# A change to a kernel

A Trainium2 kernel in Tile. Each change is traced through the code before it is run; then its result is given, and at the end why.

## The inputs

From the reference program:

~~~python
kernel_name = 'mk_conv_preact_d2_conv_nchw48_bc757a'
def setup_inputs(seed: int = 0):
    np.random.seed(seed)
    _w = jnp.asarray
    def _rec_inputs():
        import jax
        import jax.numpy as jnp
        _gk = jax.random.key(seed)
        x = -0.0004039 + 1 * jax.random.normal(jax.random.fold_in(_gk, 1), (32, 48, 64, 128), jnp.float32)
        return x
    x = _rec_inputs()
    def _L0_conv_setup():
        import jax, jax.numpy as jnp
        import numpy as np
        B, C, H, W = (32, 48, 64, 128)
        K = 5
        def _conv1d(x, w, b):
            y = jax.lax.conv_general_dilated(x, w, window_strides=(1,), padding=[(2, 2)], dimension_numbers=('NCH', 'OIH', 'NCH'))
            return y + b[None, :, None]
        key = jax.random.key(seed)
        ks = jax.random.split(key, 7)
        s = 0.02
        return {'x': jax.random.normal(ks[0], (B, C, H, W), dtype=jnp.float32), 'down_w': jax.random.normal(ks[1], (C, C, K), dtype=jnp.float32) * s, 'down_b': jax.random.normal(ks[2], (C,), dtype=jnp.float32) * s, 'right_w': jax.random.normal(ks[3], (C, C, K), dtype=jnp.float32) * s, 'right_b': jax.random.normal(ks[4], (C,), dtype=jnp.float32) * s, 'left_w': jax.random.normal(ks[5], (C, C, K), dtype=jnp.float32) * s, 'left_b': jax.random.normal(ks[6], (C,), dtype=jnp.float32) * s}
    _L0_conv_all = _L0_conv_setup()
    _L0_conv_in = {k: v for k, v in _L0_conv_all.items() if k in ('down_w', 'down_b', 'right_w', 'right_b', 'left_w', 'left_b', )}
    del _L0_conv_all
    def _L1_conv_setup():
        import jax, jax.numpy as jnp
        import numpy as np
        B, C, H, W = (32, 48, 64, 128)
        K = 5
        def _conv1d(x, w, b):
            y = jax.lax.conv_general_dilated(x, w, window_strides=(1,), padding=[(2, 2)], dimension_numbers=('NCH', 'OIH', 'NCH'))
            return y + b[None, :, None]
        key = jax.random.key(seed)
        ks = jax.random.split(key, 7)
        s = 0.02
        return {'x': jax.random.normal(ks[0], (B, C, H, W), dtype=jnp.float32), 'down_w': jax.random.normal(ks[1], (C, C, K), dtype=jnp.float32) * s, 'down_b': jax.random.normal(ks[2], (C,), dtype=jnp.float32) * s, 'right_w': jax.random.normal(ks[3], (C, C, K), dtype=jnp.float32) * s, 'right_b': jax.random.normal(ks[4], (C,), dtype=jnp.float32) * s, 'left_w': jax.random.normal(ks[5], (C, C, K), dtype=jnp.float32) * s, 'left_b': jax.random.normal(ks[6], (C,), dtype=jnp.float32) * s}
    _L1_conv_all = _L1_conv_setup()
    _L1_conv_in = {k: v for k, v in _L1_conv_all.items() if k in ('down_w', 'down_b', 'right_w', 'right_b', 'left_w', 'left_b', )}
    del _L1_conv_all
    return {
        "x": x,
        "L0_conv_down_w": _L0_conv_in["down_w"],
        "L0_conv_down_b": _L0_conv_in["down_b"],
        "L0_conv_right_w": _L0_conv_in["right_w"],
        "L0_conv_right_b": _L0_conv_in["right_b"],
        "L0_conv_left_w": _L0_conv_in["left_w"],
        "L0_conv_left_b": _L0_conv_in["left_b"],
        "L1_conv_down_w": _L1_conv_in["down_w"],
        "L1_conv_down_b": _L1_conv_in["down_b"],
        "L1_conv_right_w": _L1_conv_in["right_w"],
        "L1_conv_right_b": _L1_conv_in["right_b"],
        "L1_conv_left_w": _L1_conv_in["left_w"],
        "L1_conv_left_b": _L1_conv_in["left_b"],
    }
~~~

## The kernel

This version passes the check below. Parts that the changes do not touch are left out, as marked.

~~~python
from contextlib import ExitStack
import concourse.bass as bass
import concourse.tile as tile
from concourse import mybir
from concourse._compat import with_exitstack
F32 = mybir.dt.float32
AF = mybir.ActivationFunctionType
ALU = mybir.AluOpType
C = 48
ODD = 64
P = ODD + C
TAPS = 5
GROUPS = 16
GN_EPS = 1e-5
SIDES = (slice(0, C), slice(ODD, ODD + C))
GB = 8
E8 = 8
FULL = 128
NG = E8 * C // FULL
NQ = 4
LOAD = 16
DOWN, RIGHT, LEFT = range(3)
PIECES = (
    (0, 0, 48, 0, 0),
    (1, 0, 48, 0, 48),
    (2, 0, 32, 0, 96),
    (2, 32, 48, 1, 0),
    (3, 0, 48, 1, 16),
# ... lines 29 to 48 left out
    runs = []
    for e, c0, c1, i, p0 in PIECES:
# ... lines 51 to 56 left out
        at, to, n = mine[0]
# ... lines 58 to 66 left out
PHASES = (
# ... lines 68 to 80 left out
JOINED = (8, 9)
# ... lines 82 to 91 left out
):
    nc = tc.nc
    B, _, H, W = x.shape
    NK = W // E8
    NH = H // E8
    KQ = NK // NQ
    WQ = W // NQ
    N = NK * GB
    RUN = KQ * GB
    LINE = E8 * RUN
    UNIT = NH * LINE
    SLOT = 2 * NG * UNIT
    HALF = H // 2
    NGRP = B // GB
    BN = 512
    CHANNEL = H * W * GB
    PAD = 1024
    WEIGHTS = NG * NG * FULL
    PR = C * H // FULL
    NBN = PR * W // BN
# ... lines 112 to 114 left out
    stat_pool = ctx.enter_context(tc.tile_pool(name="stat", bufs=1))
    dram = ctx.enter_context(tc.tile_pool(name="dram", bufs=1, space=bass.MemoryType.DRAM))
    ps_step = ctx.enter_context(
        tc.tile_pool(name="ps_step", bufs=1, space=bass.MemoryType.PSUM)
    )
    ps_rows = ctx.enter_context(
        tc.tile_pool(name="ps_rows", bufs=1, space=bass.MemoryType.PSUM)
    )
    ps_stat = ctx.enter_context(
        tc.tile_pool(name="ps_stat", bufs=1, space=bass.MemoryType.PSUM)
    )
    def const(shape, name):
        return cpool.tile(shape, F32, tag=name, name=name)
    arena = const([FULL, 3 * SLOT + 4 * UNIT], "arena")
    slot = [arena[:, i * SLOT : (i + 1) * SLOT] for i in range(3)]
    stage = arena[:, 3 * SLOT :].rearrange("p (i n) -> p i n", i=4)
    early = const([FULL, 3 * WEIGHTS + NG * N + BN], "early")
# ... lines 132 to 138 left out
    mask_x = const([FULL, FULL], "mask_x")
    maskp = const([FULL, NG, FULL], "maskp")
# ... lines 141 to 145 left out
    junk = early[:, 3 * WEIGHTS + NG * N :]
# ... lines 147 to 151 left out
    source = [
# ... lines 153 to 164 left out
    taps = [
        [dram.tile([C, TAPS, C], F32, tag=f"taps{i}{j}", name=f"taps{i}{j}") for j in range(3)]
        for i in range(2)
    ]
    spill = [
        dram.tile([2 * NG, FULL, UNIT], F32, tag=f"spill{i}", name=f"spill{i}")
        for i in range(4)
    ]
    HELD = (2, 1, 0)
    held = {
        (j, half): dram.tile([NG, FULL, UNIT], F32, tag=f"held{j}{half}", name=f"held{j}{half}")
        for j in HELD
        for half in range(2)
    }
    def by_row(t, e, h0, h1):
        t = t.rearrange("c (i q a e n) -> e a c i q n", i=E8, q=NQ, a=NH, e=E8)[e, h0 // E8]
        t = t[:, h0 % E8 : h0 % E8 + h1 - h0]
        return t.rearrange("c i q n -> c (i q) n")
    def whole_row(t, e, h0, h1):
        t = t.rearrange("c (i a e n) -> e a c i n", i=E8, a=NH, e=E8)[e, h0 // E8]
        return t[:, h0 % E8 : h0 % E8 + h1 - h0]
    def x_by_row(t, e, h0, h1):
        t = t.rearrange("(i q) c (a e n) -> e a c i q n", i=E8, a=NH, e=E8)[e, h0 // E8]
# ... lines 188 to 198 stand in the diff
        t = t[q].rearrange("a (i c) (e n) -> e c (a i) n", i=E8, e=E8)
        return t[e, :, h0:h1]
    def by_unit(t, o, j):
        at = [(o * FULL, 0, FULL)]
        if o == NG - 1:
            at = [(6 * C, 0, 2 * C), (5 * C + C // 3, 2 * C, FULL)]
        t = t[j].rearrange("a m n -> m a n")
        return [(t[r : r + p1 - p0], p0, p1) for r, p0, p1 in at]
    def by_line(t):
        return t.rearrange("p (a n) -> p a n", a=NH)
    def x_put(t, r):
        t = t.rearrange("(i q) c (a n) -> i (c a) q n", i=E8, a=NH)[r % E8]
        return t.rearrange("(p r) q n -> r p q n", r=PR // E8)[r // E8]
    def by_col(t, e, j):
        return t.rearrange("c (i q n) -> i q c n", i=E8, q=NQ)[e, j]
    def part_of_rows(t, e, j):
        return t.rearrange("c (i m q n) -> i q c m n", i=E8, q=NQ, n=RUN)[e, j]
    def dma(dst, src, queue=None):
        (queue or nc.sync).dma_start(dst, src)
# ... lines 218 to 235 left out
    coeffs = {}
# ... lines 237 to 244 left out
        for c0, c1, i, p0, at, to, n in WEIGHT_RUNS:
# ... lines 246 to 264 left out
        for e, c0, c1, o, p0 in PIECES:
# ... lines 266 to 268 left out
    def make_masks():
        blocks(mask_x.rearrange("p (g n) -> p g n", g=GROUPS), E8)
        each = mask_in[:, 0]
        blocks(each.rearrange("p (g n) -> p g n", g=GROUPS), C // GROUPS)
        for e, c0, c1, o, p0 in PIECES:
            nc.gpsimd.tensor_copy(maskp[:, o, p0 : p0 + c1 - c0], each[:, c0:c1])
# ... lines 275 to 283 left out
    def stat_tile(shape, name, key):
        return stat_pool.tile(shape, F32, tag=name, name=f"{name}_{key}")
# ... lines 286 to 289 left out
        key = f"r{pair}"
        mv = stat_tile([FULL, NG, 2, GB, 2], "mv_r", key)
        for s, one in enumerate(stats):
            yield from one(mv[:, :, s], slack)
        mv = mv.rearrange("p o s b t -> p o (s b) t")
        mean_p, var_p = mv[:, :, :, 0], mv[:, :, :, 1]
        ps = ps_stat.tile([FULL, 2 * NG + 2, n], F32, tag="ps_stat", name=f"ps_{key}")
        mean, var = ps[:, 2 : 2 + NG], ps[:, 2 + NG :]
# ... lines 298 to 304 left out
        dev, mean_s, var_s, std = (
            half.rearrange("p (g b) -> p g b", g=NG)
            for t in (stats[1].sum, stats[1].dev2)
            for half in t.rearrange("p (t i) q -> t p (i q)", t=2)
        )
# ... lines 310 to 321 left out
        for _ in range(slack):
# ... lines 323 to 333 left out
        for _ in range(slack):
            yield
        scale, offset = (
            stat_pool.tile([FULL, NG, n], F32, tag=f"{t}{key}", name=f"{t}{key}")
            for t in ("scale", "offset")
        )
# ... lines 340 to 350 left out
    def scaling(key, layer, g, averages, slack=0):
        yield from averages(key, slack)
        mean_p, var_p = averages.result
# ... lines 354 to 356 left out
        ps = ps_stat.tile([FULL, 2 + 2 * NG, GB], F32, tag="ps_stat", name=f"ps_{key}")
        both = ps[:, 2:].rearrange("p (o t) b -> p o t b", t=2)
        var, mean = both[:, :, 0], both[:, :, 1]
# ... lines 360 to 366 left out
        scale, offset = (
            stat_pool.tile(
                [FULL, NG, GB], F32, tag=f"{t}{layer}{g % 2}", name=f"{t}{layer}{g}"
            )
            for t in ("scale", "offset")
        )
        coeffs[layer, g] = scale, offset
        dev = spare[:, 0:1]
        if not slack:
            far = ps[:, 1:2]
# ... lines 377 to 384 left out
            r0 = small("std")
# ... lines 386 to 399 left out
        pool.tensor_tensor(dev, dev, var_p, ALU.add)
        yield
        for _ in range(slack):
# ... lines 403 to 405 left out
        var_s = small("var")
        nc.vector.tensor_scalar(var_s, var, GN_EPS, None, ALU.add)
        nc.vector.tensor_copy(mean_s, mean)
        std = small("std")
        nc.scalar.activation(std, var_s, AF.Sqrt)
        yield
        yield
        for _ in range(slack):
            yield
        r0 = std
        nc.vector.reciprocal(r0, std)
        t0 = spare
        pool.tensor_tensor(t0, var_s, r0, ALU.mult)
        pool.tensor_tensor(t0, t0, r0, ALU.mult)
        yield
        pool.tensor_scalar(t0, t0, -0.5, 1.5, ALU.mult, ALU.add)
# ... lines 422 to 427 stand in the diff
            self.mv = stat_tile([FULL, 1, GB, 2], "mv_x", key)
            if nv:
                self.st = stat_tile([FULL, nv, NBN * 6], "bn", key)
            if nv < GB:
                self.sum, self.neg, self.dev2 = (
                    stat_tile([FULL, GB, NBN], f"{n}_x", key)[:, nv:] for n in ("sum", "neg", "dev2")
                )
        def take(self, i, nat, b):
            for n in range(nat.shape[-1] // BN):
                at = slice(6 * (i + n), 6 * (i + n + 1))
                nc.vector.bn_stats(self.st[:, b, at], nat[:, b, n * BN : (n + 1) * BN])
        def aggregate(self, b):
            nc.vector.bn_aggr(self.mv[:, 0, b], self.st[:, b])
        def take_others(self, i, nat):
            k = nat.shape[-1] // BN
            for square in (False, True):
                for b in range(self.nv, GB):
                    for n in range(k):
                        at = b - self.nv, slice(i + n, i + n + 1)
                        piece = nat[:, b, n * BN : (n + 1) * BN]
                        if square:
                            nc.scalar.activation(
                                junk,
                                piece,
                                AF.Square,
                                bias=self.neg[:, at[0], at[1]],
                                accum_out=self.dev2[:, at[0], at[1]],
                            )
                        else:
                            nc.scalar.activation(
                                junk,
                                piece,
                                AF.Identity,
                                accum_out=self.sum[:, at[0], at[1]],
                            )
                if not square:
                    at = slice(i, i + k)
                    nc.scalar.mul(self.neg[:, :, at], self.sum[:, :, at], -1.0 / BN)
        def __call__(self, key, slack):
            mv = self.mv
            pool = nc.gpsimd if slack else nc.vector
            yield
            if self.nv < GB:
                n = GB - self.nv
                mean = stat_tile([FULL, GB], "mean_x", key)[:, 0:n]
                nc.vector.tensor_reduce(mean, self.sum, mybir.AxisListType.X, ALU.add)
                nc.vector.tensor_scalar(mean, mean, 1.0 / (NBN * BN), None, ALU.mult)
                nc.vector.tensor_copy(mv[:, 0, self.nv :, 0], mean)
                yield
                dev = self.neg
                pool.tensor_tensor(
                    dev, dev, mean.unsqueeze(2).to_broadcast([FULL, n, NBN]), ALU.add
                )
                pool.tensor_tensor(dev, dev, dev, ALU.mult)
                yield
                pool.tensor_scalar(self.dev2, self.dev2, 1.0 / BN, None, ALU.mult)
                pool.tensor_tensor(dev, dev, self.dev2, ALU.add)
                for _ in range(slack):
                    yield
                var = stat_tile([FULL, GB], "var_x", key)[:, 0:n]
                nc.vector.tensor_reduce(var, dev, mybir.AxisListType.X, ALU.add)
# ... lines 489 to 494 stand in the diff
        def take(self, j, g, nat, b):
            view = nat.rearrange("p (n b) -> p b n", b=GB)
            nc.vector.bn_stats(self.st[:, g * GB + b, 6 * j : 6 * (j + 1)], view[:, b])
        def __call__(self, mv, slack):
            for g in range(NG):
                for b in range(GB):
                    nc.vector.bn_aggr(mv[:, g, b], self.st[:, g * GB + b])
                yield
    class ResultStatsA:
        def __init__(self, key):
            self.key = key
            self.sum, self.neg, self.dev2 = (
                stat_tile([FULL, NG * GB, NQ], n, key) for n in ("sum", "neg", "dev2")
            )
        def take(self, j, g, nat):
            n = UNIT // GB
            view = nat.rearrange("p (n b) -> p b n", b=GB)
            at = slice(g * GB, (g + 1) * GB)
            for b in range(GB):
                i = g * GB + b
                nc.scalar.activation(
                    junk[:, 0:n], view[:, b], AF.Identity, accum_out=self.sum[:, i, j : j + 1]
                )
            nc.scalar.mul(self.neg[:, at, j], self.sum[:, at, j], -1.0 / n)
            for b in range(GB):
                i = g * GB + b
                nc.scalar.activation(
                    junk[:, 0:n],
                    view[:, b],
                    AF.Square,
                    bias=self.neg[:, i, j : j + 1],
                    accum_out=self.dev2[:, i, j : j + 1],
                )
        def __call__(self, mv, slack):
            n = UNIT // GB
            pool = nc.gpsimd
            mean, var = mv[:, :, :, 0], mv[:, :, :, 1]
            sums = stat_tile([FULL, 2, NG, GB], "sums_r", self.key)
            flat = sums[:, 0].rearrange("p g b -> p (g b)")
# ... lines 534 to 537 left out
            dev = self.neg
# ... lines 539 to 547 left out
            flat = sums[:, 1].rearrange("p g b -> p (g b)")
            nc.vector.tensor_reduce(flat, dev, mybir.AxisListType.X, ALU.add)
            nc.vector.tensor_scalar(var, sums[:, 1], 1.0 / NQ, None, ALU.mult)
            yield
    def flat(b):
        return x[b].rearrange("c h w -> (c h w)").rearrange("(p m) -> p m", p=FULL)
    def take_in(g, r0, nat):
        n = nat.shape[-1] // W
        src = x[g * GB : (g + 1) * GB].rearrange("b c h w -> b (c h w)")
        src = src.rearrange("b (p m) -> p b m", p=FULL)
        dma(nat, src[:, :, r0 * W : (r0 + n) * W])
    def permute(nat, r0, perm, engines):
        rows = perm.shape[-1] // (W * GB)
        src = nat.rearrange("p b (r q k e) -> p r q e k b", q=NQ, k=KQ, e=E8)
        dst = perm.rearrange("p (r q e k b) -> p r q e k b", r=rows, q=NQ, e=E8, b=GB)
        for i in range(rows * NQ):
            r, q = divmod(i, NQ)
            eng = engines[i * len(engines) // (rows * NQ)]
            copy = eng.copy if eng is nc.scalar else eng.tensor_copy
            copy(dst[:, r, q], src[:, r0 + r, q])
    def put_out(g, r, perm):
# ... lines 569 to 578 stand in the diff
        first = k
        while first in JOINED:
            first -= 1
        since = k - first
        turned = (since + 1) // 2 % 2 if h < HALF else since % 2
        c = h % HALF // E8
        return HALF // E8 - 1 - c if turned else c
    def rows_at(k, h0, h1):
        places = sorted(place(k, h) for h in range(h0, h1, E8))
        at = places[0] * E8 + h0 % E8
        assert h0 // HALF == (h1 - 1) // HALF and places[-1] - places[0] == len(places) - 1
        return row_views(k)[h0 // HALF][:, :, at : at + h1 - h0]
    def row(k, h):
        return rows_at(k, h, h + 1)[:, :, 0]
    def move_rows(k, h0, h1, to_dram):
        _, layer, g = PHASES[k]
        t = (ups if to_dram else source)[layer][g]
        for h in range(h0, h1, E8):
            end = min(h1, h + E8)
            view = rows_at(k, h, end)
            for o in range(NG):
                for e, c0, c1, p0 in pieces(o):
                    here = view[p0 : p0 + c1 - c0, o]
                    if to_dram and (layer, g) in WHOLE:
                        dma(whole_row(t, e, h, end)[c0:c1], here)
                        continue
                    here = here.rearrange("p h (q n) -> p (h q) n", q=NQ)
# ... lines 606 to 612 stand in the diff
        if turned:
            for h in range(h0, h1, E8):
                take_rows(k, h, h + E8, o)
            return
        view = rows_at(k, h0, h1)
        for e, c0, c1, p0 in pieces(o):
            here = view[p0 : p0 + c1 - c0, o]
            for q in range(NQ):
                dma(
                    here[:, :, q * RUN : (q + 1) * RUN],
                    by_quarter(source[layer][g], e, h0, h1, q)[c0:c1],
                )
    def scale_rows(k, h0, h1, groups=range(NG)):
        _, layer, g = PHASES[k]
        scale, offset = coeffs[layer, g]
        view = rows_at(k, h0, h1).rearrange("p o h (k b) -> p o b (h k)", b=GB)
        for o in groups:
            for b in range(GB):
                args = view[:, o, b], scale[:, o, b : b + 1], offset[:, o, b : b + 1]
                nc.scalar.activation(
                    args[0], args[0], AF.Identity, bias=args[2], scale=args[1]
                )
    def scale_at_once(k, h0, h1, eng, o0=0, o1=NG):
        _, layer, g = PHASES[k]
        view = rows_at(k, h0, h1)[:, o0:o1]
        view = view.rearrange("p o h (k b) -> p o (h k) b", b=GB)
        for t, op in zip(coeffs[layer, g], (ALU.mult, ALU.add)):
            t = t[:, o0:o1].unsqueeze(2).to_broadcast([FULL, o1 - o0, (h1 - h0) * NK, GB])
            eng.tensor_tensor(view, view, t, op)
# ... lines 642 to 644 left out
    def load_unit(k, j, i):
        _, layer, pair = PHASES[k]
# ... lines 647 to 649 left out
        for e, c0, c1, p0 in pieces(o):
            here = unit[p0 : p0 + c1 - c0]
# ... lines 652 to 655 left out
    def spill_unit(k, i, back):
        _, layer, pair = PHASES[k]
        o, half = UNITS[i]
        here, there = quarter(k, 0)[:, half, o], spill[2 * layer + pair][i]
# ... lines 660 to 664 left out
        _, layer, pair = PHASES[k]
# ... lines 666 to 677 left out
    def add_residual(k, j, i, nat, eng=nc.gpsimd):
# ... lines 679 to 682 left out
        _, layer, pair = PHASES[k]
        o, half = UNITS[i]
        for there, p0, p1 in by_unit(source[1][2 * pair + half], o, j):
# ... lines 686 to 692 left out
        src = by_image(quarter(k, j)[:, half, o])
# ... lines 694 to 703 left out
        for n, (e, c0, c1, p0) in enumerate(pieces(o)):
# ... lines 705 to 712 left out
        src = held[j, half].rearrange("o p (a b n) -> (o p a) b n", a=NH, b=GB)
        for n, c0, c1, g, p0 in PIECES:
# ... lines 715 to 717 left out
    def step(key, weights, b_at, src, inp, dst, whole, part, turn=lambda t: t):
        ps = [
            ps_step.tile([FULL, 2 * N], F32, tag=f"step{o}", name=f"step{o}_{key}")
            for o in range(NG)
        ]
# ... lines 723 to 746 left out
        _, layer, g = PHASES[k]
# ... lines 748 to 766 left out
        _, layer, g = PHASES[ku]
# ... lines 768 to 790 left out
        _, layer, pair = PHASES[k]
# ... lines 792 to 811 left out
    def scans(k):
        if PHASES[k][0] == "rows":
# ... lines 814 to 816 left out
            end = last.rearrange("p (o n) -> p o n", o=NG)
# ... lines 818 to 830 left out
    def at(t, fn, *args):
        agenda.append((t, len(agenda), fn, args))
    def spread(t, gen, every):
        def go(t):
            if next(gen, "end") != "end":
                at(t + every, go, t + every)
                agenda.sort(key=lambda a: a[:2])
        at(t, go, t)
    def plan_input(g, times, work, lag, nats, perms):
        stats = InputStats(f"x{g}", 0)
        rows = nats[0].shape[-1] // W
        ahead, pieces_of = len(nats), rows * W // BN
        per = rows * W * GB // perms[0].shape[-1]
        for j, t in enumerate(times):
            nat = nats[j % ahead]
            if g > 1:
                at(t - 5.5, take_in, g, rows * j, nat)
            for i in range(per):
                perm, r = perms[i % len(perms)], i * rows // per
                at(t + i * work / per, permute, nat, r, perm, [nc.gpsimd])
                at(t + i * work / per + 4, put_out, g, rows * j + r, perm)
            at(t + lag, stats.take_others, pieces_of * j, nat)
            if g == 1 and j + ahead < len(times):
                at(t + 7, take_in, g, rows * (j + ahead), nat)
        t += work + lag + (0, 2, 4, 4)[g]
        spread(t, scaling(f"x{g}", 0, g, stats, 0), 1)
    def plan_rows(k, t0, prev):
        layer = PHASES[k][1]
        down, up = (2 if k in JOINED else 1), (2 if k + 1 in JOINED else 1)
        t_up = t0 + down * (H - 1)
        if k == 1:
            ahead, scaled = (-34, -18, -3, 12), (-12, -2, 17, 33)
        elif prev == "cols":
            ahead, scaled = (-28, -12, 4, 20), (-13, 3, 19, 35)
        else:
            ahead, scaled = (-54, -43, 0, 11), (-22, -8, 16, 30)
            if not PHASES[k][1]:
                ahead, scaled = (-36, -26, 0, 11), (-18, -8, 16, 30)
        if k in JOINED:
            for i in range(H // E8):
                h, t = i * E8, t0 + 2 * i * E8
                for o in range(NG):
                    at(t - 34 + 2 * o, take_rows, k, h, h + E8, o)
                at(t - 17, scale_rows, k, h, h + E8)
        elif k:
            for i in range(4):
                if PHASES[k][1]:
                    for o in range(NG):
                        t = t0 + ahead[i] - 2 + 3 * o
                        at(t, take_rows, k, i * LOAD, (i + 1) * LOAD, o)
                else:
                    at(t0 + ahead[i], move_rows, k, i * LOAD, (i + 1) * LOAD, False)
                at(t0 + scaled[i], scale_rows, k, i * LOAD, (i + 1) * LOAD)
        following = PHASES[k + 1][0] == "cols"
        for i in range(H // E8):
            h0 = H - E8 * (i + 1)
            t = t_up + up * (H - 1 - h0)
# ... lines 888 to 900 left out
    def plan_cols(k, t0, prev):
        _, layer, pair = PHASES[k]
        n = 2 * NG
        after = prev == "cols"
        for i in range(n):
            early = 30 if after else 58 if k - 1 in JOINED else 54
# ... lines 907 to 913 left out
        end = left + W - 1
# ... lines 915 to 923 left out
        stats = None
        if layer == 0:
            stats = ResultStatsV(f"r{2 * pair}"), ResultStatsA(f"r{2 * pair + 1}")
        tiles = [stage[:, i] for i in range(4)]
# ... lines 928 to 962 left out
        if layer and not final:
            todo = [(j, half, e) for j in HELD for half in range(2) for e in range(E8)]
            for n, what in enumerate(todo):
                at(end + 63 + 1.9 * n, let_result, *what)
        if final:
            at(end + 4, last_results, k)
    def last_tiles(k):
        s = slot[slots(k)[2]].rearrange("p (i n) -> p i n", i=2 * NG)
        return [s[:, i] for i in range(2 * NG)]
    def last_results(k):
        for i, nat in enumerate(last_tiles(k)):
            perm = (*(stage[:, n] for n in range(4)), *spare_tiles)[i]
            add_residual(k, 0, i, nat, nc.vector)
            permute_unit(k, 0, i, perm, (nc.scalar, nc.gpsimd, nc.vector))
            store_result(k, 0, i, perm)
    starts, end = [], 0
    for k, (kind, *_) in enumerate(PHASES):
        n = (H if kind == "rows" else W) - 1
        starts.append(end - 2 * n if k in JOINED else end)
        end = starts[-1] + (2 if k in JOINED else 1) * n + (2 if k + 1 in JOINED else 1) * n
    for k, (kind, layer, _) in enumerate(PHASES):
        (plan_rows if kind == "rows" else plan_cols)(k, starts[k], PHASES[k - 1][0])
# ... lines 985 to 992 stand in the diff
    times = [starts[2] + 7 + 15 * j for j in range(6)]
    plan_input(3, times, 6, 1, nats, tiles[2:4])
    def more_weights(key, layer, way):
        load_weights(key, layer, way)
    at(starts[1] + 20, load_row_masks)
    at(starts[1] + 40, spread_row_masks)
    at(starts[3] + 50, more_weights, "right", 0, RIGHT)
    at(starts[3] + 54, more_weights, "left", 0, LEFT)
    at(starts[5] + 70, more_weights, "down1", 1, DOWN)
    at(starts[6] + 50, more_weights, "right", 1, RIGHT)
    at(starts[6] + 54, more_weights, "left", 1, LEFT)
    def first_group():
        def aside(dst, src):
            dma(dst, src, nc.scalar)
# ... lines 1007 to 1029 stand in the diff
            for j in range(TAPS):
                d, si = divmod(TAPS - 1 - j, 2)
                to = kernel[0:C, j * C : (j + 1) * C]
                dma(to, w[SIDES[si], 0, DOWN, d, SIDES[0]], nc.scalar if j % 2 else nc.sync)
            dma(kernel[0:C, TAPS * C :], bias[0:C].rearrange("c l k -> c (l k)"), nc.scalar)
        def make_ident():
            nc.vector.memset(shift[:, 0 : 2 * (span + FULL)], 0.0)
            for s, (p0, p1) in enumerate(SETS):
                at = s * (span + FULL)
                whole, part = shift[:, at : at + span], shift[:, at + span : at + span + FULL]
                for t, base in ((whole, start), (part, 2 * C - C // 3)):
                    nc.gpsimd.affine_select(
                        t,
                        t,
                        pattern=[[1, t.shape[-1]]],
                        compare_op=ALU.not_equal,
                        fill=1.0,
                        base=p0 - base,
                        channel_multiplier=-1,
                    )
                other = slice(ODD, FULL) if p0 == 0 else slice(0, ODD)
                nc.gpsimd.memset(shift[other, at : at + span + FULL], 0.0)
                nc.gpsimd.memset(part[:, 0 : 2 * C], 0.0)
            for s, (p0, p1) in enumerate(SETS):
                at = s * (span + FULL)
                nc.gpsimd.affine_select(
# ... lines 1056 to 1060 left out
                    base=p1 - 1,
                    channel_multiplier=-1,
                )
        def place_kernel(i):
            ps = ps_rows.tile([FULL, BN], F32, tag=f"rows{i}", name=f"rows{i}")
            todo = [(selects(PIECES[0]), zeros, slice(0, NG * FULL + 6))]
            for piece in PIECES:
                e, c0, c1, o, p0 = piece
                if o == i:
                    m = selects(piece)
                    for run in WEIGHT_RUNS:
                        if run[0:4] == (c0, c1, i, p0):
                            _, _, _, _, at, to, n = run
                            todo.append((m, kernel[:, at : at + n], slice(to, to + n)))
                    tail = slice(NG * FULL, NG * FULL + 6)
                    todo.append((m, kernel[:, TAPS * C :], tail))
            for j, (lhs, rhs, to) in enumerate(todo):
# ... lines 1078 to 1110 stand in the diff
            nc.scalar.copy(
                row_views(0)[0][:, o, s * four : (s + 1) * four],
# ... lines 1113 to 1176 stand in the diff
        while agenda and agenda[0][0] <= t:
            _, _, fn, args = agenda.pop(0)
            in_order(fn, *args)
    for k in range(len(PHASES)):
        for units, one in scans(k):
            catch_up(done)
            in_order(one)
            done += units
    catch_up(float("inf"))
_WAYS = ("down", "right", "left")
def _weights(np, inputs):
    w = np.zeros((P, 2, 3, 3, P), np.float32)
    b = np.zeros((P, 2, 3), np.float32)
    for layer in range(2):
        for way, name in enumerate(_WAYS):
            taps = np.asarray(inputs[f"L{layer}_conv_{name}_w"]).transpose(2, 1, 0)
            bias = np.asarray(inputs[f"L{layer}_conv_{name}_b"])
            for so in range(2):
                b[SIDES[so], layer, way] = bias
# ... lines 1196 to 1205 left out
    same = (group[:, None] == group[None, :]) & (group[:, None] >= 0)
    return np.where(same, np.float32(GROUPS / (2 * C)), np.float32(0))
def kernel(**inputs):
# ... lines 1209 to 1216 left out
        nc.dram_tensor(name, a.shape, mybir.dt.from_np(a.dtype), kind="ExternalInput").ap()
        for name, a in arrays.items()
    ]
    args.append(nc.dram_tensor("out_0", x.shape, F32, kind="ExternalOutput").ap())
# ... lines 1221 to 1224 left out
~~~

## The check

Each version is built for the chip and then run in the instruction-level simulator with its race detector on. The run must end, and the outputs must be finite and agree with the reference within bounds. A version can fail by a data race, a semaphore race, a deadlock, NaN or inf, wrong values, a read of memory that it has not written, or a refusal by the build. The simulator fills memory that was never written with NaN and refuses most reads of bytes that still belong to an earlier tile. Tile gives a tile its slot at its first write; tiles of one tag take their slots in the order in which the code first writes them, while other ready work may be reordered; a deadlock over slots is found when the kernel is built.

## Change 1, to the kernel above

~~~diff
--- before.py
+++ after.py
@@ -188,11 +188,6 @@
         return t[:, h0 % E8 : h0 % E8 + h1 - h0].rearrange("c i q n -> c (i q) n")
     def x_by_col(t, e, j):
         return t[e * NQ + j]
-    def natural_row(t, e, h0, h1):
-        return t.rearrange("c h q (e n) -> e c (h q) n", e=E8)[e, :, h0 * NQ : h1 * NQ]
-    def natural_put(t, r):
-        t = t.rearrange("c (a i) q n -> i (c a) (q n)", i=E8)[r % E8]
-        return t.rearrange("(p r) n -> r p n", r=PR // E8)[r // E8]
     def natural_col(t, e, j):
         return t.rearrange("c (a i) q n -> i q c a n", i=E8)[e, j]
     def by_quarter(t, e, h0, h1, q):
@@ -422,6 +417,39 @@
         pool.tensor_tensor(scale, r0, t0, ALU.mult)
         pool.tensor_tensor(offset, mean_s, scale, ALU.mult)
         pool.tensor_scalar(offset, offset, -1.0, None, ALU.mult)
+    def first_scaling(stats, masks, masks_out):
+        key = "x0"
+        mean_p, var_p = stats.mv[:, :, 0], stats.mv[:, :, 1]
+        ps = ps_stat.tile([FULL, 2 + 2 * NG, GB], F32, tag="ps_stat", name=f"ps_{key}")
+        var, mean = ps[:, 2 : 2 + NG], ps[:, 2 + NG :]
+        dev, r0 = (stat_tile([FULL, NG, GB], n, key) for n in ("dev", "std"))
+        dev = dev[0:P, 0]
+        def over_sets(to, weights, rhs):
+            for s, side in enumerate(SIDES):
+                nc.tensor.matmul(to, weights[side], rhs[side], start=s == 0, stop=s == 1)
+        over_sets(ps[0:P, 0], masks, mean_p)
+        for o in range(NG):
+            over_sets(mean[:, o], masks_out[:, o], mean_p)
+        scale, offset = (
+            stat_pool.tile([FULL, NG, GB], F32, tag=f"{t}00", name=f"{t}00")
+            for t in ("scale", "offset")
+        )
+        coeffs[0, 0] = scale, offset
+        far = ps[0:P, 1]
+        nc.vector.tensor_tensor(far, mean_p, ps[0:P, 0], ALU.subtract)
+        nc.vector.tensor_tensor(dev, mean_p, ps[0:P, 0], ALU.subtract)
+        nc.vector.tensor_tensor(far, far, dev, ALU.mult)
+        nc.vector.tensor_tensor(dev, far, var_p, ALU.add)
+        for o in range(NG):
+            over_sets(var[:, o], masks_out[:, o], dev)
+        nc.vector.tensor_scalar(var, var, GN_EPS, None, ALU.add)
+        nc.scalar.activation(r0, var, AF.Sqrt)
+        nc.vector.reciprocal(r0, r0)
+        nc.vector.tensor_tensor(var, var, r0, ALU.mult)
+        nc.vector.tensor_tensor(var, var, r0, ALU.mult)
+        nc.vector.tensor_scalar(var, var, -0.5, 1.5, ALU.mult, ALU.add)
+        nc.vector.tensor_tensor(scale, var, r0, ALU.mult)
+        nc.vector.scalar_tensor_tensor(offset, mean, -1.0, scale, ALU.mult, ALU.mult)
     class InputStats:
         def __init__(self, key, nv):
             self.nv = nv
@@ -489,6 +517,46 @@
                 nc.vector.tensor_scalar(mv[:, 0, self.nv :, 1], var, 1.0 / NBN, None, ALU.mult)
                 yield
             self.result = mv[:, :, :, 0], mv[:, :, :, 1]
+    class FirstStats:
+        def __init__(self, n):
+            key = "x0"
+            self.mv = stat_tile([FULL, 1, GB, 2], "mv_x", key)[0:P, 0]
+            self.nv = 6
+            self.st = stat_tile([FULL, self.nv, n * 6], "bn", key)[0:P]
+            part, neg = (stat_tile([FULL, GB, NBN], f"{t}_x", key) for t in ("sum", "neg"))
+            part, neg = (t.rearrange("p b n -> p (b n)")[0:P] for t in (part, neg))
+            m = (GB - self.nv) * n
+            self.part = part[:, 0 : 3 * m].rearrange("p (b i t) -> p b i t", i=n, t=3)
+            self.neg = neg[:, 0:m].rearrange("p (b i) -> p b i", i=n)
+            nc.vector.memset(self.part[:, :, :, 0], float(BN))
+        def take(self, i, nat):
+            for b in range(self.nv):
+                nc.vector.bn_stats(self.st[:, b, 6 * i : 6 * (i + 1)], nat[0:P, b])
+        def take_others(self, i, nat):
+            others = range(GB - self.nv)
+            for b in others:
+                nc.scalar.activation(
+                    junk[0:P],
+                    nat[0:P, self.nv + b],
+                    AF.Identity,
+                    scale=1.0 / BN,
+                    accum_out=self.part[:, b, i, 1:2],
+                )
+            nc.scalar.mul(self.neg[:, :, i], self.part[:, :, i, 1], -1.0)
+            for b in others:
+                nc.scalar.activation(
+                    junk[0:P],
+                    nat[0:P, self.nv + b],
+                    AF.Square,
+                    bias=self.neg[:, b, i : i + 1],
+                    accum_out=self.part[:, b, i, 2:3],
+                )
+        def aggregate(self):
+            for b in range(GB):
+                st = self.st[:, b] if b < self.nv else self.part[:, b - self.nv]
+                if b >= self.nv:
+                    st = st.rearrange("p i t -> p (i t)")
+                nc.vector.bn_aggr(self.mv[:, b], st)
     class ResultStatsV:
         def __init__(self, key):
             self.st = stat_tile([FULL, NG * GB, NQ * 6], "bn", key)
@@ -569,10 +637,7 @@
         n = perm.shape[-1] // (W * GB)
         for i in range(n):
             one = perm[:, i * W * GB : (i + 1) * W * GB]
-            if g:
-                dma(x_put(source[0][g], r + i), one.rearrange("p (q n) -> p q n", q=NQ))
-            else:
-                dma(natural_put(source[0][g], r + i), one)
+            dma(x_put(source[0][g], r + i), one.rearrange("p (q n) -> p q n", q=NQ))
     def row_views(k):
         return [slot[i].rearrange("p (o h n) -> p o h n", o=NG, h=HALF) for i in slots(k)]
     def place(k, h):
@@ -606,7 +671,7 @@
                     if to_dram:
                         dma(by_row(t, e, h, end)[c0:c1], here)
                     else:
-                        dma(here, (x_by_row if g else natural_row)(t, e, h, end)[c0:c1])
+                        dma(here, x_by_row(t, e, h, end)[c0:c1])
     def take_rows(k, h0, h1, o):
         _, layer, g = PHASES[k]
         turned = h1 - h0 > E8 and place(k, h0) > place(k, h0 + E8)
@@ -985,8 +1050,8 @@
     def wide_nat(i0, n):
         return arena[:, i0 : i0 + GB * n * W].rearrange("p (b m) -> p b m", b=GB)
     tiles = [stage[:, i] for i in range(4)]
-    nats1 = [wide_nat(2 * SLOT + i * UNIT * 2, 4) for i in range(4)]
-    plan_input(1, [starts[0] + 44 + 7.5 * j for j in range(6)], 5, 1, nats1, tiles[2:4])
+    nats1 = [wide_nat(2 * SLOT + i * UNIT * 2, 4) for i in (1, 2, 0, 3)]
+    plan_input(1, [starts[0] + 48 + 7.5 * j for j in range(6)], 5, 1, nats1, tiles[2:4])
     nats = [wide_nat(3 * SLOT, 4)]
     times = [starts[1] + 7 + 15 * j for j in range(6)]
     plan_input(2, times, 6, 1, nats, tiles[2:4])
@@ -1007,23 +1072,29 @@
         shift = wt["left"].rearrange("p i n -> p (i n)")
         start = 7 * C // 3
         span = 2 * FULL + start - C // 3 - ODD
-        SETS = ((0, C), (ODD, ODD + C))
+        SETS = tuple((side.start, side.stop) for side in SIDES)
         def selects(piece, s=0):
             e, c0, c1, o, p0 = piece
             at = s * (span + FULL)
             at += span if c0 and p0 else start - p0 + c0
             return shift[:, at : at + FULL]
-        rows = PR // 2
         four = E8 // 2
         n = W * GB
-        parts = [wide_nat(SLOT + i * SLOT, rows) for i in range(2)]
-        top = wide_nat(3 * SLOT, four)
-        turned = stage[:, 2:4].rearrange("p i n -> p (i n)").rearrange("p (r n) -> p r n", n=n)
-        stats = InputStats("x0", GB)
+        chunks = H // E8
+        slot1, slot2, wide = SLOT, 2 * SLOT, four * n
+        nats = [wide_nat(slot2 + i * wide, four) for i in range(3)]
+        nats += [wide_nat(slot1 + i * wide, four) for i in range(3)]
+        nats += [nats[2], nats[1]]
+        def whole(at):
+            return arena[:, at : at + wide].rearrange("p (r n) -> p r n", n=n)
+        ways = [whole(at) for at in (3 * SLOT, 3 * SLOT + wide, slot2)]
+        turned = [ways[i] for i in (0, 1, 2, 0, 1, 2, 1, 0)]
+        stats = FirstStats(chunks)
         free = WEIGHTS + 2 * n
         zeros = early[:, free : free + NG * FULL + 6]
         free += NG * FULL + 6
         kernel = early[:, free : free + TAPS * C + 6]
+        masks, masks_out = mask_x[:, 0:P], maskp
         def load_kernel():
             nc.vector.memset(kernel, 0.0)
             nc.vector.memset(zeros, 0.0)
@@ -1078,33 +1149,16 @@
                 nc.tensor.matmul(ps[:, to], lhs, rhs, start=j == 0, stop=j == len(todo) - 1)
             nc.scalar.copy(wt["down0"][:, i], ps[:, 0 : NG * FULL])
             nc.scalar.copy(bd[:, i].rearrange("p l k -> p (l k)"), ps[:, NG * FULL :][:, 0:6])
-        free = [
-            row_views(0)[0][:, o, h : h + 8].rearrange("p h n -> p (h n)")
-            for h in (8, 16, 24)
-            for o in range(NG)
-        ]
-        free += [early[:, WEIGHTS + i * n : WEIGHTS + (i + 1) * n] for i in range(2)]
-        free += [turned[:, r] for r in range(four)]
-        order = [*range(0, 4), *range(8, 12), *range(4, 8), *range(16, 20)]
-        order += [*range(12, 16), *range(20, 24)]
-        free += [top.rearrange("p b m -> p (b m)")[:, r * n : (r + 1) * n] for r in range(four)]
-        tiles = free + free[3:]
-        put = [0]
-        def put_rows(*engines):
-            for eng in engines:
-                r, perm = order[put[0]], tiles[put[0]]
-                put[0] += 1
-                permute(parts[r // rows], r % rows, perm, (eng,))
-                put_out(0, r, perm)
         def rows_by_product(s, o):
             ps = ps_rows.tile([FULL, four * N], F32, tag=f"rows{o}", name=f"rows{o}_{s}")
-            src = turned.rearrange("p r (q e n) -> p e r q n", q=NQ, e=E8)
+            src = turned[0].rearrange("p r (q e n) -> p e r q n", q=NQ, e=E8)
             mine = [piece for piece in PIECES if piece[3] == o]
+            p0, p1 = SETS[s]
             for i, piece in enumerate(mine):
                 nc.tensor.matmul(
                     ps.rearrange("p (r q n) -> p r q n", r=four, q=NQ),
-                    selects(piece, s),
-                    src[:, piece[0]],
+                    selects(piece, s)[p0:p1],
+                    src[p0:p1, piece[0]],
                     start=i == 0,
                     stop=i == len(mine) - 1,
                 )
@@ -1113,64 +1167,113 @@
                 ps.rearrange("p (r n) -> p r n", n=N),
             )
         pool, act = nc.gpsimd, nc.scalar
-        def scale_shared(h0, h1):
-            scale_rows(0, h0, h1, range(1))
-            for o in range(1, NG):
-                scale_at_once(0, h0, h1, pool, o, o + 1)
+        src = x[0:GB].rearrange("b c h w -> c b (h w)")
+        def load(i):
+            for s, (p0, p1) in enumerate(SETS):
+                at = (i * E8 + s * four) * W
+                queue = act if i == 0 and s else nc.sync
+                here = src[:, :, at : at + four * W]
+                dma(nats[i][p0:p1], here, queue)
+                if i in (0, 5) and not s:
+                    dma(nats[i][C:ODD], here[0 : ODD - C], queue)
+        def turn(i, *engines):
+            for r in range(four):
+                engine = engines[r % len(engines)]
+                permute(nats[i][0:P], r, turned[i][0:P, r], (engine,))
+        def move(i):
+            parts = turned[i].rearrange("p r (q e n) -> p e r q n", q=NQ, e=E8)
+            for s, (p0, p1) in enumerate(SETS):
+                h = i * E8 + s * four
+                view = rows_at(0, h, h + four)
+                for e, c0, c1, o, q0 in PIECES:
+                    here = view[q0 : q0 + c1 - c0, o]
+                    dma(
+                        here.rearrange("p h (q n) -> p h q n", q=NQ),
+                        parts[p0 + c0 : p0 + c1, e],
+                    )
+        def put(i):
+            for s, (p0, p1) in enumerate(SETS):
+                h = i * E8 + s * four
+                to = source[0][0][:, h : h + four]
+                dma(to.rearrange("c h q n -> c h (q n)"), turned[i][p0:p1])
+        between = slice(ODD // 2, ODD)
+        load(0)
+        for i in (1, 2):
+            nc.vector.memset(nats[i][between], 0.0)
         load_kernel()
-        src = x[0:GB].rearrange("b c h w -> c b (h w)")
-        queues = (nc.sync, nc.scalar)
-        here = [src[:, :, s * four * W : (s + 1) * four * W] for s in range(2)]
-        for s, (p0, p1) in enumerate(SETS):
-            dma(top[p0:p1], here[s], queues[s])
-        for s, (p0, p1) in enumerate(SETS):
-            dma(top[p1 : p0 + ODD], here[s][0 : ODD - C], queues[s])
-        for i in range(2):
-            for b in range(GB):
-                dma(parts[i][:, b], flat(b)[:, i * rows * W : (i + 1) * rows * W])
+        dma(masks[0:P], mask, nc.scalar)
+        load(1)
+        load(2)
         nc.vector.memset(junk[:, BN - 1 :], 0.0)
         nc.scalar.activation(junk[:, BN - 1 :], junk[:, BN - 1 :], AF.Sqrt)
         make_ident()
-        for r in range(four):
-            permute(top, r, turned[:, r], ((pool, act)[r % 2],))
-        for o in range(NG):
-            rows_by_product(0, o)
-        make_masks()
-        for b in range(GB):
-            stats.take(0, parts[0], b)
-        for o in range(NG):
-            put_rows(pool, act)
-            rows_by_product(1, o)
-        for o in range(NG):
-            put_rows(pool, act)
-            place_kernel(o)
-        for b in range(GB):
-            stats.take(NBN // 2, parts[1], b)
-            stats.aggregate(b)
-        put_rows(act, pool, act)
-        for _ in scaling("x0", 0, 0, stats):
-            pass
+        pool.memset(nats[3][between], 0.0)
+        there = nats[4][between].rearrange("p b n -> p (b n)")
+        act.copy(there, zeros[between, 0:1].to_broadcast(there.shape))
+        for i in range(3, 6):
+            load(i)
+        place_kernel(0)
+        turn(0, pool, act)
+        place_kernel(1)
+        place_kernel(2)
+        stats.take(0, nats[0])
+        stats.take_others(0, nats[0])
+        turn(1, pool)
+        stats.take(1, nats[1])
+        stats.take_others(1, nats[1])
+        rows_by_product(0, 0)
+        turn(2, pool, act)
+        stats.take(2, nats[2])
+        stats.take_others(2, nats[2])
+        load(6)
+        load(7)
+        rows_by_product(0, 1)
+        for i in range(3, 6):
+            stats.take(i, nats[i])
+            stats.take_others(i, nats[i])
+            for j in ((2, 3), (4,), (5,))[i - 3]:
+                rows_by_product(*divmod(j, NG))
+        for e, c0, c1, o, q0 in PIECES:
+            pool.tensor_copy(masks_out[0:P, o, q0 : q0 + c1 - c0], masks[0:P, c0:c1])
+        for i in range(6, chunks):
+            stats.take(i, nats[i])
+            stats.take_others(i, nats[i])
+        move(1)
+        put(0)
+        stats.aggregate()
+        first_scaling(stats, masks, masks_out)
         scale_at_once(0, 0, 2, nc.vector)
         scale_at_once(0, 2, 4, nc.vector)
-        put_rows(pool, act, pool)
-        move_rows(0, 8, 12, False)
-        put_rows(pool, act, pool, act, pool, act)
-        scale_shared(8, 12)
-        for h in (12, 16, 20, 24, 32, 40, 48, 56):
-            end = h + (four if h < 24 else E8)
-            move_rows(0, h, end, False)
-            if h < 40:
-                scale_shared(h, end)
+        scale_rows(0, 8, 16)
+        put(1)
+        move(2)
+        put(2)
+        turn(3, pool)
+        turn(4, pool)
+        move(3)
+        put(3)
+        turn(5, pool)
+        turn(7, pool)
+        move(4)
+        put(4)
+        turn(6, pool)
+        for i in (5, 6):
+            move(i)
+            put(i)
         take_in(1, 0, nats1[0])
+        move(7)
+        take_in(1, four, nats1[1])
+        put(7)
     in_order(first_group)
-    for h in (4, 6):
-        for o in range(NG):
-            at(starts[0] + h - 3, scale_at_once, 0, h, h + 2, nc.vector, o, o + 1)
-    at(starts[0] + 10, scale_rows, 0, 40, 48)
-    for j in range(1, 4):
-        at(starts[0] + 22 + j, take_in, 1, 4 * j, nats1[j])
-    at(starts[0] + 26, scale_at_once, 0, 48, 56, nc.gpsimd)
-    at(starts[0] + 33, scale_at_once, 0, 56, 64, nc.gpsimd)
+    for i in range(2 * NG):
+        j, o = divmod(i, NG)
+        h = E8 // 2 + 2 * j
+        at(starts[0] + i, scale_at_once, 0, h, h + 2, nc.vector, o, o + 1)
+    at(starts[0] + 12, make_masks)
+    for i in range(2, H // E8):
+        at(starts[0] + E8 * i - 11, scale_rows, 0, E8 * i, E8 * (i + 1))
+    for j in (2, 3):
+        at(starts[0] + 25 + 4 * j, take_in, 1, 4 * j, nats1[j])
     agenda.sort(key=lambda a: a[:2])
     done = 0
     def catch_up(t):
~~~

### Trace

1. The hunks in order.
 - `natural_row` and `natural_put` are removed.
 - `first_scaling` is added. It uses one `ps_stat` tile, tags `dev`, `std`, `scale00`, `offset00`, and `masks`/`masks_out`.
 - `FirstStats` is added. It uses tags `mv_x`, `bn`, `sum_x`, `neg_x`, and `junk`.
 - `put_out` and `move_rows` now use `x_put` and `x_by_row` for every g.
 - `nats1` is reordered to `(1, 2, 0, 3)`, and `plan_input(1, ...)` starts at `starts[0] + 48` in place of 44.
 - `first_group` is rewritten: eight chunks in arena slots 1 and 2 and stage, turned through three `ways`, then SBUF-to-SBUF `move` and DRAM `put`.
 - The start-up agenda is changed: scales, `make_masks`, `take_in`.

2. Removed helpers. `put` writes `source[0][0][:, h : h + four]` in c h q n form, which `natural_col` still reads. In the printed lines the two deleted names are used only in the `put_out` and `move_rows` branches that go too. Closed.

3. Statistics. Constants: UNIT = 2048, SLOT = 12288, BN = 512, NBN = 6, chunks = 8. `nat[0:P, b]` holds 4*128 = 512 elements, one bn record. `st` is 6 by 48. `part` needs 3*2*8 = 48 of 8*6 = 48 elements; `neg` needs 16. Each triple is 512, mean, squared deviation, all written by the memset and the two `accum_out`. Closed.

4. `first_scaling`. Do its instructions take two PSUM inputs? `far = mean_p - ps[0:P, 0]` has one; `far * dev` has one; `var * r0` has one; `scalar_tensor_tensor(offset, mean, -1.0, scale...)` has one. The matmul groups share a bank but each closes before the next opens. The Trainium skill's PSUM page says `first_mm` clears bits and not data, so earlier results stay. `masks_out` columns are filled by all PIECES over rows 0:P before use. Closed.

5. Are partitions 48 to 63 of each `nat` written before `nats[i][0:P]` is read? Chunks 0 and 5 have the extra load; 1 and 2 get the vector memset; 3 the pool memset; 4 the copy from `zeros`, itself set in `load_kernel`. Chunks 6 and 7 reuse the memory of 2 and 1, whose middle partitions stay written. Closed.

6. Reuse in the arena. `turned[2]` is the memory of `nats[0]`, written after chunk 0 is turned, but `stats.take(0)` comes first as well. `load(6)` and `load(7)` follow turns and statistics 2 and 1. `turn(3)` writes way 0 after `put(0)`; `turn(4)` way 1 after `put(1)`; `turn(5)` way 2 after `put(2)`; `turn(7)` way 0 after `put(3)`; `turn(6)` way 1 after `put(4)`. If rows from 32 lie in slot 1, `move(4)` overwrites nats 3 to 5 only after their turns. `nats1[0]` and `nats1[1]` are loaded after `turn(7)` and `turn(6)`. The `slots` lines are left out, but nothing printed contradicts this. Closed as far as printed.

7. Scales. Rows 4 to 7 are scaled at times 0 to 5 in pairs: h = 4 at 0, 1, 2 and h = 6 at 3, 4, 5, each ahead of its row. Rows 16 to 23 are scaled at 5, rows 56 to 63 at 45. Closed.

8. The shifted plan for group 1. `rows` = 512/128 = 4, `per` = 4096 // 2048 = 2, work = 5. For j = 0, t = 48, and `put_out` falls at 52 and 54.5. For j = 3, t = 70.5, with 74.5 and 77. For j = 5, t = 85.5; `at(t + i * work / per + 4, put_out, ...)` gives 89.5 for r = 20 and 85.5 + 2.5 + 4 = 92.0 for r = 22. Before the change the last one was 88.0.

9. When is that DRAM tensor read? `starts[0]` = 0 and end = 63 + 63 = 126, so `starts[1]` = 126, as neither 0 nor 1 is in JOINED. In `plan_rows`, `k == 1` has `ahead = (-34, ...)`, so `move_rows, 1, 0, 16, False` is at 126 - 34 = 92.0. The PHASES table is left out, but `k == 1` in `plan_rows` and the inputs 2 and 3 planned from `starts[1]` and `starts[2]` fit phase 1 being rows of layer 0, group 1.

10. Which comes first at a tie of 92.0? Entries are `(t, len(agenda), fn, args)` sorted on `a[:2]`. The loop over PHASES calls `plan_rows` before `plan_input(1, ...)`, so `move_rows` has the smaller index and is popped first. All values are exact binary floats, so the tie is real. `catch_up` emits in that order.

11. Do the bytes overlap? `x_put(t, 22)` takes i = 6 and ca = 3p + 2. For p = 2, ca = 8: channel 1, a = 0, row 6. Its companion r = 23 is row 7. `move_rows(1, 0, 16)` reads a = 0 and 1, all i, all channels, through `x_by_row`. It therefore reads channel 1, rows 6 and 7, of `source[0][1]`, and their only write is emitted later. Tile then sees a write after a read, and keeps the late write behind the read. The read finds never-written DRAM, filled with NaN. For comparison, group 2's last `put_out` is at 82 + 3 + 4 = 89 after `starts[1]`, against a read at 126 - 36 = 90, so that one is still ordered properly.

12. Remaining places: `take_in` for j = 2 and 3 at 33 and 37 precedes the permutes at 63 and 70.5. `make_masks` at 12 rewrites the masks after `first_scaling` used them. Scaling for group 1 begins at 93.5, ahead of `scale_rows` at 114. Nothing further.

13. Weighing: the start-up rewrite traces clean, while the move from 44 to 48 puts the last store of group 1 behind the first load of phase 1 in program order, on every schedule. The forecast is a read of DRAM bytes not yet written; NaN travelling onward is the alternative label for the same fault.

Verdict before the run: it reads memory that it has not written, or goes out of bounds (chance of passing: 8 in 100).

### Result

The version failed with a data race.

~~~text
PsumBankConflict: PSUM bank conflict (core 0): PE WRITE(ps_x0_444) and the earlier PE WRITE(ps_x0_444) both use PSUM bank 6, partitions 0-31, and nothing orders them: the earlier instruction is PE instruction #59 and engine PE is only synchronized with PE instructions through #58. PSUM collision: two Tensor Engine matmuls from different row tiles (stationary operands at SBUF partitions 0 and 64, tiling mode 64x128) write the same PSUM bank quadrant (partitions 0-111 and 0-111) without ordering. The PE array runs different row tiles of one tiling mode concurrently; on trn2 this is NRT error 1004 (PSUM_COLLISION) at 4 or more fp32 columns per matmul and silently wrong sums at 1-2 columns.
Prior Instruction I-447 :  PE Matmult wait:S[DVE_49]>=63 out=[dt.float32@ps_x0_444_set:[[64, 112], [1, 8]]] in=[dt.float32@mv_x_x0_132_set:[[16, 48], [2, 8]], dt.float32@mask_x_76_set:[[128, 48], [1, 112]]] start_tensor_calc=True stop_tensor_calc=False tile_size=(64, 128) tile_position=(0, 0) 
Current Instruction I-448 :  PE Matmult out=[dt.float32@ps_x0_444_set:[[64, 112], [1, 8]]] in=[dt.float32@mv_x_x0_132_set+1024:[[16, 48], [2, 8]], dt.float32@mask_x_76_set+8192:[[128, 48], [1, 112]]] start_tensor_calc=False stop_tensor_calc=True tile_size=(64, 128) tile_position=(64, 0) 
~~~

## Trying a fix

The message names PE writes I-447 and I-448, both to `ps_x0_444` in PSUM bank 6, with stationary operands at partitions 0 and 64. In `first_scaling`, `over_sets` issues one matmul per entry of `SIDES`: 48 rows from partition 0, then 48 from 64. These are different row tiles writing one bank, and queue order does not separate them. Step 4 checked only the accumulation flags. A repair must put each sum on one row tile: one matmul over `0:P`, whose middle rows are written, with mask rows 48 to 63 likely zero. All five sums go through `over_sets`. Separately, steps 8 to 11 hold: the last `put_out` ties at 92.0 behind its reader `move_rows`. Spacing 7 keeps the start at 48 and ends at 89.5.

~~~diff
--- before.py
+++ after.py
@@ -426,6 +426,5 @@
         dev = dev[0:P, 0]
         def over_sets(to, weights, rhs):
-            for s, side in enumerate(SIDES):
-                nc.tensor.matmul(to, weights[side], rhs[side], start=s == 0, stop=s == 1)
+            nc.tensor.matmul(to, weights[0:P], rhs[0:P], start=True, stop=True)
         over_sets(ps[0:P, 0], masks, mean_p)
         for o in range(NG):
@@ -1052,5 +1051,5 @@
     tiles = [stage[:, i] for i in range(4)]
     nats1 = [wide_nat(2 * SLOT + i * UNIT * 2, 4) for i in (1, 2, 0, 3)]
-    plan_input(1, [starts[0] + 48 + 7.5 * j for j in range(6)], 5, 1, nats1, tiles[2:4])
+    plan_input(1, [starts[0] + 48 + 7 * j for j in range(6)], 5, 1, nats1, tiles[2:4])
     nats = [wide_nat(3 * SLOT, 4)]
     times = [starts[1] + 7 + 15 * j for j in range(6)]
~~~

Each sum becomes one 112-row matmul from partition 0, so no second row tile writes bank 6. The new risk is rows 48 to 63: their statistics are finite, and the result is right only if the mask is zero there, which the printed `group[:, None] >= 0` suggests. With spacing 7 the last store is at 89.5, ahead of the read at 92, and each tile's store still precedes its next permute. Faults in left-out lines remain possible. Chance of passing: 80 in 100.

The patched version passed the check.

The run confirms that the patched version ends without a bank conflict and agrees with the reference; it was not run on a chip. The matmul hunk cures the fault by leaving one row tile. "All five sums" is false: with `NG` = 3, `over_sets` is called seven times. "Step 4 checked only the accumulation flags" is false as well: that step also checked the PSUM inputs and the columns of `masks_out`. "A repair must put each sum on one row tile" is too strict: a semaphore wait between the two matmuls, or a PSUM tile for each row tile with the two added afterwards, would also keep the writes apart. The zero mask rows were guessed from the printed `group[:, None] >= 0`; the lines that set `group` are left out. Spacing 7 gives up part of the later plan; no run tested that hunk alone.

## Why change 1 failed

The deciding rule is in the message and in the Trainium skill's PSUM page: different row tiles of one tiling mode may not write one bank and quadrant at once, and software has to order them. `start` and `stop` control accumulation and order nothing.

Before the change, group 0 went through `scaling`, with statistics over all 128 partitions. Its matmul lines are left out, but a sum there likely needed no split.

`rows_by_product` also uses two row positions. Its set 0 and set 1 tiles share tag `rows{o}` in a `bufs=1` pool, so set 1 waits for the `nc.scalar.copy` of set 0.

The plan's own rule is separate: Tile takes a dependence from program order, so a store emitted after its reader cannot feed it. The start at 44 kept the last store at 88.0, ahead of the read.

The bank fault is real on a chip: the message and the page give error 1004 at 4 or more columns.

The trace in hindsight. Step 4 went wrong. It tested PSUM input counts and `first_mm` bits, then wrote "each closes before the next opens". It left out which rows of the array the two matmuls inside one group use. `for s, side in enumerate(SIDES)`, with `SIDES = (slice(0, C), slice(ODD, ODD + C))`, shows two row tiles into the same `to`, with nothing between them. That was visible before the run.

Steps 8 to 11 recount correctly: the last `put_out` and the first `move_rows` tie, and the read is emitted first. The patched version puts that store at 89.5, ahead of the read at 92. No run showed this fault alone, because the bank conflict stopped the first version. Step 13 called the start-up rewrite clean and ranked the later fault first.

To carry over. When two matmuls whose stationary operands lie in different row tiles of one tiling mode write one PSUM bank and quadrant, as the two halves of a split contraction do here, check the row tile of each matmul and what orders the pair, because queue order on TensorE does not protect one bank and quadrant across row tiles of one tiling mode.
